# A change to a kernel

A Trainium2 kernel in raw Bass. Each change is traced through the code before it is run; then its result is given, and at the end why.

## The inputs

From the reference program:

~~~python
kernel_name = 'mk_audio_tower_d2_tok_audfeat512_r4_4d01a3'
~~~

The reference program's inputs, by name, type and shape:

~~~text
x: float32 [16, 750, 128]
L0_tok_kernel: float32 [3, 128, 384]
L0_attn_q_w: float32 [128, 128]
L0_attn_kv_w: float32 [256, 128]
L0_ffn_Wg: float32 [128, 8]
L0_ffn_W1: float32 [8, 128, 256]
L0_ffn_b1: float32 [8, 256]
L0_ffn_W2: float32 [8, 256, 128]
L0_ffn_b2: float32 [8, 128]
L1_attn_W_in: float32 [128, 512]
L1_attn_b_in: float32 [512]
L1_attn_Wq: float32 [64, 32]
L1_attn_Wk: float32 [64, 32]
L1_attn_Wv: float32 [64, 64]
L1_attn_W_out: float32 [512, 128]
L1_attn_b_out: float32 [128]
L1_ffn_gate_w: float32 [8, 128]
L1_ffn_gate_b: float32 [8]
L1_ffn_sw1: float32 [2, 512, 128]
L1_ffn_sb1: float32 [2, 512]
L1_ffn_sw2: float32 [2, 128, 512]
L1_ffn_sb2: float32 [2, 128]
L1_ffn_rw1: float32 [8, 512, 128]
L1_ffn_rb1: float32 [8, 512]
L1_ffn_rw2: float32 [8, 128, 512]
L1_ffn_rb2: float32 [8, 128]
~~~

## The kernel

This version passes the check below. Parts that the changes do not touch are left out, as marked.

~~~python
from contextlib import ExitStack
import concourse.bass as bass
from concourse import mybir
F32 = mybir.dt.float32
F32R = mybir.dt.float32r
ALU = mybir.AluOpType
ACT = mybir.ActivationFunctionType
AX = mybir.AxisListType
P = 128
B = 16
T_IN = 750
WINDOW = 3
# ... lines 13 to 69 left out
def weights_and_statistics(nc, g, jobs, tag, taken):
    CHUNK, RING = 4, 4
    N = B * TILES
# ... lines 73 to 78 left out
    with ExitStack() as ctx:
# ... lines 80 to 84 left out
        diff, spread, std = sb("diff", [P, N]), sb("spread", [P, N]), sb("std", [P, N])
# ... lines 86 to 94 left out
        with nc.Block() as block:
# ... lines 96 to 130 left out
            def _(dve):
                dve.memset(eps[:, :], EPS)
                rounded = 0
                for j, (hi, lo, view, turned) in enumerate(pieces):
# ... lines 135 to 141 left out
                    for t in [] if taken else range(N * j // len(pieces), N * (j + 1) // len(pieces)):
                        dve.bn_stats(stats[:, t, :], g.h[:, t, :]).then_inc(stats_done, 1)
                if not taken:
                    dve.wait_ge(stats_done, N)
# ... lines 146 to 865 left out
def route(nc, g, logits, gates, k_tokens, k_experts, tag):
    N = B * TILES
    with ExitStack() as ctx:
        def sb(name, shape, dt=F32):
            return ctx.enter_context(nc.sbuf_tensor(f"{name}_{tag}", shape, dt))
        peak = sb("peak", [P, N])
        probs = logits
        total = sb("total", [P, N])
# ... lines 874 to 879 left out
        wins, beats = [sb(s, [P, N, E_N]) for s in ("wins", "beats")] if k_experts else (None, None)
# ... lines 881 to 884 left out
        def spread(a):
            return a[:, :].unsqueeze(2).broadcast_to([P, N, E_N])
        with nc.Block() as block:
            @block.vector
            def _(dve):
# ... lines 890 to 900 left out
                if k_experts:
                    then(dve.memset(wins[:, :, :], 0.0))
                    then(dve.memset(beats[:, :, :], 0.0))
                    for e in range(E_N):
                        one = flat[:, :, e:e + 1]
                        if e:
                            then(dve.tensor_tensor(beats[:, :, 0:e], one.broadcast_to([P, N, e]), flat[:, :, 0:e],
                                                   ALU.is_gt))
                        if e < E_N - 1:
                            then(dve.tensor_tensor(beats[:, :, e + 1:E_N], one.broadcast_to([P, N, E_N - 1 - e]),
# ... lines 911 to 951 left out
def gated_ffn(nc, g, w1_hi, w1_lo, b1, w2_hi, w2_lo, b2, shared_b2, blocks, shared, gates, out, tag):
# ... lines 953 to 971 left out
    with ExitStack() as ctx:
# ... lines 973 to 988 left out
        (centred, ready, turned, rounded, split, up_done, gelu_done, hi_done, lo_done, hid_used, gated, summed,
# ... lines 990 to 998 left out
        with nc.Block() as block:
# ... lines 1000 to 1047 left out
            def _(pe):
# ... lines 1049 to 1065 left out
                def narrow(b, slot, k):
# ... lines 1067 to 1074 left out
                    last.then_inc(hid_used, 1)
# ... lines 1076 to 1104 left out
            def _(act):
# ... lines 1106 to 1111 left out
                def step(b, slot):
                    for k in range(UP):
# ... lines 1114 to 1120 left out
                        if at_least(b, 1) or k >= RING:
                            act.wait_ge(hid_used, b * UP + (k - RING + 1))
# ... lines 1123 to 1129 left out
            def _(dve):
# ... lines 1131 to 1139 left out
                def take(b, slot, item):
                    e = item - FIRST
                    dve.wait_ge(hid_used, b * UP + (last_of(item) + 1))
# ... lines 1143 to 1315 left out
def slice_attention(nc, g, w, slots):
    with ExitStack() as ctx:
# ... lines 1318 to 1351 left out
        A, B_, C, D = range(4)
# ... lines 1353 to 1358 left out
        START = {A: 2, B_: 1, C: 1, D: 1}
        def place(job, b):
            pair, at = PLACE[job]
            if job in AHEAD:
                if isinstance(b, int) and b == 0:
                    return pair, AHEAD[job]
                return pair, b * ROUND[pair] + (START[pair] - ROUND[pair] + at)
            if isinstance(b, int) and b == B - 1:
                at = LEFT[job]
            return pair, b * ROUND[pair] + (START[pair] + at)
# ... lines 1369 to 1659 left out
def expert_records(nc, g, w, records):
    RING = 4
    LATE = 2
    pieces = [(e, side) for e in range(E_N) for side in range(2)]
    with ExitStack() as ctx:
# ... lines 1665 to 1678 left out
        with nc.Block() as block:
            @block.sync
            def _(sp):
# ... lines 1682 to 1689 left out
                for j, (e, side) in enumerate(pieces):
# ... lines 1691 to 1695 left out
                    if j >= LATE:
                        store(j - LATE)
                for j in range(len(pieces) - LATE, len(pieces)):
# ... lines 1699 to 1735 left out
def dispatch(nc, g, logits, rows, places, second, table):
    N = B * TILES
    BLOCKS_AT_MOST = -(-B * T // BLOCK)
    HALF_N = N // 2
    with ExitStack() as ctx:
# ... lines 1741 to 1746 left out
        peak, total = sb("peak", [P, N]), sb("total", [P, N])
        hot = [sb(f"hot{k}", [P, N, E_N]) for k in range(TOP)]
        top = [sb(f"top{k}", [P, N]) for k in range(TOP)]
        first = sb("first", [P, N])
        mask = sb("mask", [P, N, E_N], F32R)
        counts, upto = sb("counts", [P, N, E_N]), sb("upto", [P, E_N, N])
        ids, one_row = sb("ids", [P, E_N]), sb("one_row", [P, N])
# ... lines 1754 to 1760 left out
        place = sb("place", [P, N])
        dest = sb("dest", [P, TOP, N], I32)
# ... lines 1763 to 1765 left out
        def spread(a):
            return a[:, :].unsqueeze(2).broadcast_to([P, N, E_N])
        def along(a):
            return a[:, :].unsqueeze(1).broadcast_to([P, N, E_N])
# ... lines 1770 to 1773 left out
        with nc.Block() as block:
            @block.gpsimd
            def _(pool):
# ... lines 1777 to 1782 left out
                pool.iota(marks_i[:, :], [[BLOCK, BLOCKS_AT_MOST]], base=0, channel_multiplier=0).then_inc(made, 1)
                pool.iota(order_i[:, :], [[1, ROUTED]], base=0, channel_multiplier=0).then_inc(made, 1)
                for k in range(TOP):
                    last = pool.iota(dest[:, k, :], [[TOP * P, N]], base=k, channel_multiplier=TOP)
                last.then_inc(made, 1)
                pool.wait_ge(made, CONSTANTS)
                pool.affine_select(out=below[:, :], in_=ramp[:, :], compare_op=ALU.is_gt,
                                   fill=0.0, base=0, pattern=[[1, P]], channel_multiplier=-1).then_inc(made, 1)
                pool.affine_select(out=real[:, :], in_=real[:, :], compare_op=ALU.is_gt, fill=0.0, base=LAST,
                                   pattern=[[0, 1]], channel_multiplier=-1).then_inc(made, 1)
            @block.vector
            def _(dve):
                count = [0]
                def then(ins):
                    count[0] += 1
                    ins.then_inc(chain, 1)
                    dve.wait_ge(chain, count[0])
                then(dve.tensor_reduce(peak[:, :], flat, AX.X, ALU.max))
                then(dve.tensor_tensor(flat, flat, spread(peak), ALU.subtract))
                dve.wait_ge(exped, 1)
                then(dve.tensor_reduce(total[:, :], flat, AX.X, ALU.add))
                then(dve.reciprocal(total[:, :], total[:, :]))
                then(dve.tensor_tensor(flat, flat, spread(total), ALU.mult))
                dve.wait_ge(made, CONSTANTS + 2)
                then(dve.tensor_copy(marks[:, :], marks_i[:, :]))
                then(dve.tensor_copy(order[:, :], order_i[:, :]))
                for k in range(TOP):
                    then(dve.tensor_reduce(top[k][:, :], flat, AX.X, ALU.max))
                    then(dve.tensor_tensor(hot[k][:, :, :], flat, spread(top[k]), ALU.is_equal))
                    then(dve.tensor_tensor(hot[k][:, :, :], hot[k][:, :, :], along(ids), ALU.mult))
                    then(dve.tensor_reduce(first[:, :], hot[k][:, :, :], AX.X, ALU.min))
                    then(dve.tensor_tensor(hot[k][:, :, :], spread(first), along(ids), ALU.is_equal))
                    if k < TOP - 1:
                        then(dve.scalar_tensor_tensor(out=flat, in0=hot[k][:, :, :], scalar=-2.0, in1=flat,
                                                      op0=ALU.mult, op1=ALU.add))
                then(dve.tensor_tensor(mask[:, :, :], hot[0][:, :, :], hot[1][:, :, :], ALU.add))
                part = mask[:, (TILES - 1) * B:N, :]
                dve.tensor_scalar(part, part.bitcast(F32), real[:, :], None, ALU.mult).then_inc(masked, 1)
                dve.wait_ge(counted, 1)
                then(dve.tensor_copy(counts[:, :, :].rearrange("p (h n) e -> p h (n e)", h=2), in_all[:, :, 0:HALF_N * E_N]))
                for e in range(E_N):
                    last = dve.tensor_tensor_scan(upto[:, e, :], one_row[:, :], counts[:, :, e], 0.0, ALU.mult, ALU.add)
                then(last)
                then(dve.tensor_tensor(over[:, :, :], upto[:, :, N - 1:N].broadcast_to([P, E_N, BLOCKS_AT_MOST]),
                                       marks[:, :].unsqueeze(1).broadcast_to([P, E_N, BLOCKS_AT_MOST]), ALU.is_gt))
                then(dve.tensor_reduce(blocks[:, :], over[:, :, :], AX.X, ALU.add))
                then(dve.tensor_tensor_scan(ends[:, :], one_row[:, 0:E_N], blocks[:, :], 0.0, ALU.mult, ALU.add))
                then(dve.tensor_tensor(base[:, :], ends[:, :], blocks[:, :], ALU.subtract))
                then(dve.tensor_scalar(base[:, :], base[:, :], float(BLOCK), None, ALU.mult))
                then(dve.tensor_tensor(counts[:, :, :], upto[:, :, :].rearrange("p e n -> p n e"), counts[:, :, :],
                                       ALU.subtract))
                then(dve.tensor_tensor(counts[:, :, :], counts[:, :, :], along(base), ALU.add))
                halves = counts[:, :, :].rearrange("p (h n) e -> p h (n e)", h=2)
                then(dve.tensor_tensor(halves, in_tile[:, :, 0:HALF_N * E_N], halves, ALU.add))
                for k in range(TOP):
                    then(dve.tensor_tensor(hot[k][:, :, :], hot[k][:, :, :], counts[:, :, :], ALU.mult))
                    then(dve.tensor_reduce(place[:, :], hot[k][:, :, :], AX.X, ALU.add))
                    then(dve.tensor_copy(by_batch(places[:, k, :]), by_tile(place[:, :])))
                dve.tensor_copy(rows[:, :, P].bitcast(I32), dest[:, 0, :])
                dve.tensor_copy(by_batch(rows[:, :, P + 1]), by_tile(top[0][:, :]))
                dve.tensor_copy(second[:, 0, :].bitcast(I32), dest[:, 1, :])
                then(dve.tensor_copy(by_batch(second[:, 1, :]), by_tile(top[1][:, :])))
                then(dve.tensor_tensor(passed[:, :, :], order[:, :].unsqueeze(2).broadcast_to([P, ROUTED, E_N]),
                                       ends[:, :].unsqueeze(1).broadcast_to([P, ROUTED, E_N]), ALU.is_ge))
                then(dve.tensor_reduce(owner[:, :], passed[:, :, :], AX.X, ALU.add))
                then(dve.tensor_scalar(owner[:, :], owner[:, :], float(E_N - 1), None, ALU.min))
                dve.tensor_copy(table[:, :], owner[:, :])
            @block.scalar
            def _(act):
                act.wait_ge(chain, 2)
                act.activation(flat, flat, ACT.Exp).then_inc(exped, 1)
            @block.tensor
            def _(pe):
                pe.wait_ge(masked, 1)
                pe.wait_ge(made, CONSTANTS + 2)
                for h in range(2):
                    cols = mask[:, h * HALF_N:(h + 1) * HALF_N, :].rearrange("p n e -> p (n e)")
                    pe.matmul(in_tile[:, h, 0:HALF_N * E_N], below[:, :], cols, start=True, stop=True)
                    last = pe.matmul(in_all[:, h, 0:HALF_N * E_N], every[:, :], cols, start=True, stop=True)
                last.then_inc(counted, 1)
# ... lines 1863 to 1869 stand in the diff
    sizes = [(SHARED if kind == "shared" else 1) * UNIT for kind, _ in chunks]
    starts = [sum(sizes[:m]) for m in range(len(chunks))]
    ENDS = sum(sizes)
    chunk_of = [m for m, size in enumerate(sizes) for _ in range(size)]
# ... lines 1874 to 1880 stand in the diff
        def sb(name, shape, dt=F32):
            return ctx.enter_context(nc.sbuf_tensor(f"m_{name}", shape, dt))
        def ps(name, shape):
            return ctx.enter_context(nc.psum_tensor(f"m_{name}", shape, F32))
        sem = semaphores(nc, ctx, "_x")
        weights = sb("weights", [P, WEIGHTS, REC], F32R)
        row_in = sb("row_in", [P, ROWS_IN, SUB, RECORD])
        y_hi, y_lo = sb("hi", [P, 2, BLOCK], F32R), sb("lo", [P, 2, BLOCK], F32R)
        hid = sb("hid", [P, RING, BLOCK])
        hid_hi, hid_lo = sb("hid_hi", [P, RING, BLOCK], F32R), sb("hid_lo", [P, RING, BLOCK], F32R)
        made = sb("made", [P, 2, BLOCK])
        gated = sb("gated", [P, 2, SUB, P])
        turn, back = ps("turn", [P, SUB, P]), ps("back", [P, SUB, P])
        up = [ps(f"up{k}", [P, BLOCK]) for k in range(UPS)]
        down = [ps(f"down{k}", [P, BLOCK]) for k in range(2)]
        turned, rounded, split, up_done, gelu_done, hi_done, lo_done, hid_used = (
            sem(s) for s in ("turned", "rounded", "split", "up_done", "gelu_done", "hi_done", "lo_done", "hid_used"))
        kept, turned_back, returned, scattered, renamed, summed, added = (
            sem(s) for s in ("kept", "turned_back", "returned", "scattered", "renamed", "summed", "added"))
        weights_in = [sem(f"weights_in{k}") for k in range(WEIGHTS)]
        rows_in = [sem(f"rows_in{k}") for k in range(ROWS_IN)]
        sent = [sem(f"sent{k}") for k in range(ROWS_IN)]
        pair_in = [sem(f"pair_in{k}") for k in range(WEIGHTS)]
        stored = sem("stored")
        def up_weights(m, k, part):
            kind, i = chunks[m]
            if kind == "shared":
                return (w1_hi, w1_lo)[part][:, k, :]
            return weights[:, i % WEIGHTS, part * HID_E + k * P:part * HID_E + (k + 1) * P]
        def down_weights(m, k, part):
            kind, i = chunks[m]
            if kind == "shared":
                return (w2_hi, w2_lo)[part][:, k, :]
            return weights[:, i % WEIGHTS, (2 + part) * HID_E + k * P:(2 + part) * HID_E + (k + 1) * P]
        def up_bias(m, k):
            kind, i = chunks[m]
            if kind == "shared":
                return b1[:, 0, k:k + 1]
            return weights[:, i % WEIGHTS, 4 * HID_E + k:4 * HID_E + k + 1].bitcast(F32)
        def pair_of(b):
            return weights[:, b % WEIGHTS, 0:TILES * TOP * P].bitcast(F32).rearrange("p (c k d) -> p c k d", c=TILES, k=TOP)
        def down_bias(m):
            kind, i = chunks[m]
            if kind == "shared":
                return b2
            return weights[:, i % WEIGHTS, 4 * HID_E + UNIT:4 * HID_E + UNIT + 1].bitcast(F32)
        with nc.Block() as block:
            @block.sync
            def _(sp):
                def fetch_rows(i):
                    if i >= ROWS_IN:
                        sp.wait_ge(sent[i % ROWS_IN], 16 * SUB * (i // ROWS_IN))
                    sp.dma_start(row_in[:, i % ROWS_IN, :, :],
                                 slots[i * BLOCK:(i + 1) * BLOCK, :].rearrange("(p q) d -> p q d", q=SUB)
                                 ).then_inc(rows_in[i % ROWS_IN], 16)
                def fetch_weights(i):
                    if i >= WEIGHTS:
                        sp.wait_ge(kept, routed_at[i - WEIGHTS] + 1)
                    owner = sp.value_load(table[0:1, i:i + 1], min_val=0, max_val=E_N - 1)
                    sp.dma_start(weights[:, i % WEIGHTS, :].bitcast(F32),
                                 records[bass.ds(owner, 1), :, :].rearrange("o p c -> (o p) c")
                                 ).then_inc(weights_in[i % WEIGHTS], 16)
                for i in range(WEIGHTS):
                    fetch_weights(i)
                sp.wait_ge(scattered, 16 * TOP * N)
                for i in range(AHEAD):
                    fetch_rows(i)
                for i in range(ROUTED):
                    if i + AHEAD < ROUTED:
                        fetch_rows(i + AHEAD)
                    if i + WEIGHTS < ROUTED:
                        fetch_weights(i + WEIGHTS)
                def fetch_pair(b):
                    first, whole = b * TILES * P * TOP, (TILES - 1) * P * TOP
                    if b >= WEIGHTS:
                        sp.wait_ge(added, b - WEIGHTS + 1)
                    sp.dma_start(pair_of(b)[:, 0:TILES - 1, :, :].rearrange("p c k d -> p c (k d)"),
                                 sums[first:first + whole, :].rearrange("(c p k) d -> p c (k d)", p=P, k=TOP)
                                 ).then_inc(pair_in[b % WEIGHTS], 16)
                    sp.dma_start(pair_of(b)[0:LAST, TILES - 1, :, :].rearrange("p k d -> p (k d)"),
                                 sums[first + whole:first + whole + LAST * TOP, :].rearrange("(p k) d -> p (k d)", k=TOP)
                                 ).then_inc(pair_in[b % WEIGHTS], 16)
                def store(b):
                    sp.wait_ge(added, b + 1)
                    sp.dma_start(out[b, 0:(TILES - 1) * P, :].rearrange("(c p) d -> p c d", p=P),
                                 g.h[:, b * TILES:(b + 1) * TILES - 1, :]).then_inc(stored, 16)
                    sp.dma_start(out[b, (TILES - 1) * P:T, :], g.h[0:LAST, (b + 1) * TILES - 1, :]).then_inc(stored, 16)
                for k in range(ROWS_IN):
                    sp.wait_ge(sent[k], 16 * SUB * len(range(k, ROUTED, ROWS_IN)))
                sp.wait_ge(kept, routed_at[ROUTED - 1] + 1)
                for b in range(WEIGHTS):
                    fetch_pair(b)
                for b in range(B):
                    store(b)
                    if b + WEIGHTS < B:
                        fetch_pair(b + WEIGHTS)
                sp.wait_ge(stored, 32 * B)
            @block.gpsimd
            def _(pool):
                for k in range(TOP):
                    if k:
                        pool.wait_ge(scattered, 16 * N * k)
                        pool.tensor_copy(rows[:, :, P:P + 1], second[:, 0, :].unsqueeze(2)).then_inc(renamed, 1)
                        pool.tensor_copy(rows[:, :, P + 1:P + 2], second[:, 1, :].unsqueeze(2)).then_inc(renamed, 1)
# ... lines 1985 to 1990 stand in the diff
                for i in range(ROUTED):
                    pool.wait_ge(returned, routed_at[i] + 1)
                    for q in range(SUB):
                        pool.indirect_dma_start(out=sums, out_offset=bass.IndirectOffsetOnAxis(
                            ap=row_in[:, i % ROWS_IN, q, P:P + 1].bitcast(U32), axis=0),
                            in_=gated[:, i % 2, q, :], in_offset=None,
                            bounds_check=TOP * N * P - 1, oob_is_err=False).then_inc(sent[i % ROWS_IN], 16)
                for b in range(B):
                    pool.wait_ge(pair_in[b % WEIGHTS], 32 * (b // WEIGHTS + 1))
                    pool.wait_ge(returned, shared_at[((b + 1) * TILES - 1) // SUB] + 1)
                    h = g.h[:, b * TILES:(b + 1) * TILES, :]
                    pool.tensor_tensor(h, h, pair_of(b)[:, :, 0, :], ALU.add).then_inc(summed, 1)
            @block.tensor
            def _(pe):
                def turn_rows(m):
                    kind, i = chunks[m]
                    if kind == "routed":
                        pe.wait_ge(rows_in[i % ROWS_IN], 16 * (i // ROWS_IN + 1))
                    if m:
                        pe.wait_ge(split, m)
                    for q in range(SUB):
                        src = rows[:, i * SUB + q, 0:P] if kind == "shared" else row_in[:, i % ROWS_IN, q, 0:P]
                        last = pe.transpose(turn[:, q, :], src, g.ident[:, :])
                    last.then_inc(turned, 1)
                def widen(f):
                    m = chunk_of[f]
                    kind, i = chunks[m]
                    if f == starts[m]:
                        pe.wait_ge(split, m + 1)
                        if kind == "routed":
                            pe.wait_ge(weights_in[i % WEIGHTS], 16 * (i // WEIGHTS + 1))
                    if f >= UPS:
                        pe.wait_ge(gelu_done, f - UPS + 1)
                    for j, (part, y) in enumerate([(0, y_hi), (0, y_lo), (1, y_hi)]):
                        last = pe.matmul(up[f % UPS][:, :], up_weights(m, f - starts[m], part), y[:, m % 2, :],
                                         start=(j == 0), stop=(j == 2))
                    last.then_inc(up_done, 1)
                def narrow(f):
                    m = chunk_of[f]
                    pe.wait_ge(lo_done, f + 1)
                    if f == starts[m] and m >= 2:
                        pe.wait_ge(kept, m - 1)
                    for j, (part, x) in enumerate([(0, hid_hi), (0, hid_lo), (1, hid_hi)]):
                        last = pe.matmul(down[m % 2][:, :], down_weights(m, f - starts[m], part), x[:, f % RING, :],
                                         start=(f == starts[m] and j == 0), stop=(f == last_of(m) and j == 2))
                    last.then_inc(hid_used, 1)
                def turn_back(m):
                    pe.wait_ge(kept, m + 1)
                    if m:
                        pe.wait_ge(returned, m)
                    for q in range(SUB):
                        last = pe.transpose(back[:, q, :], made[:, m % 2, q * P:(q + 1) * P], g.ident[:, :])
                    last.then_inc(turned_back, 1)
                turn_rows(0)
                for f in range(ENDS):
                    m = chunk_of[f]
                    widen(f)
                    if f >= LAG:
                        narrow(f - LAG)
                    if f == starts[m] + sizes[m] - TURN and m + 1 < len(chunks):
                        turn_rows(m + 1)
                    if f >= BACK + 1 and f - BACK - 1 == last_of(chunk_of[f - BACK - 1]):
                        turn_back(chunk_of[f - BACK - 1])
                for f in range(ENDS - LAG, ENDS):
                    narrow(f)
                for m in range(chunk_of[ENDS - BACK - 2] + (ENDS - BACK - 2 == last_of(chunk_of[ENDS - BACK - 2])),
                               len(chunks)):
                    turn_back(m)
            @block.scalar
            def _(act):
                def round_hid(f):
                    act.wait_ge(gelu_done, f + 1)
                    if f >= RING:
                        act.wait_ge(hid_used, f - RING + 1)
                    act.copy(hid_hi[:, f % RING, :], hid[:, f % RING, :]).then_inc(hi_done, 1)
                for f in range(ENDS):
                    m = chunk_of[f]
                    act.wait_ge(up_done, f + 1)
                    if f >= RING:
                        act.wait_ge(lo_done, f - RING + 1)
                    act.activation(hid[:, f % RING, :], up[f % UPS][:, :], ACT.Gelu, bias=up_bias(m, f - starts[m])
                                   ).then_inc(gelu_done, 1)
                    if f:
                        round_hid(f - 1)
                round_hid(ENDS - 1)
            @block.vector
            def _(dve):
                def split_rows(m):
                    dve.wait_ge(turned, m + 1)
                    if m >= 2:
                        dve.wait_ge(up_done, starts[m - 1])
                    flat = turn[:, :, :].rearrange("p q d -> p (q d)")
                    dve.tensor_copy(y_hi[:, m % 2, :], flat).then_inc(rounded, 1)
                    dve.wait_ge(rounded, m + 1)
                    dve.tensor_tensor(y_lo[:, m % 2, :], flat, y_hi[:, m % 2, :].bitcast(F32), ALU.subtract
                                      ).then_inc(split, 1)
                def split_hid(f):
                    dve.wait_ge(hi_done, f + 1)
                    dve.tensor_tensor(hid_lo[:, f % RING, :], hid[:, f % RING, :], hid_hi[:, f % RING, :].bitcast(F32),
                                      ALU.subtract).then_inc(lo_done, 1)
                def keep(m):
                    dve.wait_ge(hid_used, last_of(m) + 1)
                    if m >= 2:
                        dve.wait_ge(turned_back, m - 1)
                    dve.tensor_scalar(made[:, m % 2, :], down[m % 2][:, :], down_bias(m), None, ALU.add).then_inc(kept, 1)
                def give_back(m):
                    kind, i = chunks[m]
                    dve.wait_ge(turned_back, m + 1)
                    if kind == "shared":
                        h = g.h[:, i * SUB:(i + 1) * SUB, :]
                        dve.tensor_tensor(h, back[:, :, :], h, ALU.add).then_inc(returned, 1)
                        return
                    if i >= 2:
                        dve.wait_ge(sent[(i - 2) % ROWS_IN], 16 * SUB * ((i - 2) // ROWS_IN + 1))
                    dve.tensor_tensor(gated[:, i % 2, :, :], back[:, :, :],
                                      row_in[:, i % ROWS_IN, :, P + 1:P + 2].broadcast_to([P, SUB, P]), ALU.mult
                                      ).then_inc(returned, 1)
                def add_pair(b):
                    dve.wait_ge(summed, b + 1)
                    h = g.h[:, b * TILES:(b + 1) * TILES, :]
                    dve.tensor_tensor(h, h, pair_of(b)[:, :, 1, :], ALU.add).then_inc(added, 1)
                split_rows(0)
# ... lines 2113 to 2120 stand in the diff
                        split_rows(m + 2)
                    if f >= EVAC and f - EVAC == last_of(chunk_of[f - EVAC]):
                        keep(chunk_of[f - EVAC])
                    if f >= BACK and f - BACK == last_of(chunk_of[f - BACK]):
# ... lines 2125 to 2131 stand in the diff
    BLOCKS = SHARED * UNIT
    with ExitStack() as ctx:
        def sb(name, shape, dt=F32):
            return ctx.enter_context(nc.sbuf_tensor(name, shape, dt))
        records = nc.dram_tensor("e_records", (E_N, P, REC), F32, kind="Internal").ap()
        sums = nc.dram_tensor("e_sums", (TOP * N * P, P), F32, kind="Internal").ap()
        expert_records(nc, g, w, records)
        w1_hi, w1_lo = sb("e_w1_hi", [P, BLOCKS, P], F32R), sb("e_w1_lo", [P, BLOCKS, P], F32R)
        w2_hi, w2_lo = sb("e_w2_hi", [P, BLOCKS, P], F32R), sb("e_w2_lo", [P, BLOCKS, P], F32R)
        b1 = sb("e_b1", [P, 1, BLOCKS])
        shared_b2 = sb("e_sb2", [P, 1, SHARED])
        rows = sb("e_rows", [P, N, RECORD])
        places = sb("e_places", [P, TOP, N], U32)
        second = sb("e_second", [P, TOP, N])
        table = sb("e_table", [P, ROUTED], I32)
        with ExitStack() as inner:
            gate_bias = inner.enter_context(nc.sbuf_tensor("e_gate_b", [P, E_N], F32))
            wg_hi = inner.enter_context(nc.sbuf_tensor("e_wg_hi", [P, 1, WIDE], F32R))
            wg_lo = inner.enter_context(nc.sbuf_tensor("e_wg_lo", [P, 1, WIDE], F32R))
            logits = inner.enter_context(nc.sbuf_tensor("e_logits", [P, TILES, B, E_N], F32))
            ups = [(w1_hi[:, e * UNIT:(e + 1) * UNIT, :], w1_lo[:, e * UNIT:(e + 1) * UNIT, :],
                    w["L1_ffn_sw1"][e].rearrange("(j f) d -> f j d", f=P), True) for e in range(SHARED)]
            downs = [(w2_hi[:, e * UNIT:(e + 1) * UNIT, :], w2_lo[:, e * UNIT:(e + 1) * UNIT, :],
                      w["L1_ffn_sw2"][e].rearrange("d (j f) -> d j f", f=P), True) for e in range(SHARED)]
            weights_and_statistics(nc, g, [
                (wg_hi[:, :, AT:AT + E_N], wg_lo[:, :, AT:AT + E_N], w["L1_ffn_gate_w"].rearrange("e (o d) -> e o d", o=1), True),
                *ups, *downs,
                (shared_b2[:, :, :], None, w["L1_ffn_sb2"].rearrange("e (o d) -> e o d", o=1), True),
                (b1[:, :, :], None, w["L1_ffn_sb1"].rearrange("e (j o f) -> (e j) o f", o=1, f=P), True)], "e", True)
            load_small(nc, [
                (gate_bias[:, :], w["L1_ffn_gate_b"].unsqueeze(0).broadcast_to([P, E_N]), None)], "e")
            with nc.Block() as block:
                @block.vector
                def _(dve):
                    dve.tensor_tensor(shared_b2[:, :, 0], shared_b2[:, :, 0], shared_b2[:, :, 1], ALU.add)
            router_logits(nc, g, wg_hi, wg_lo, gate_bias, logits, "e", rows)
            dispatch(nc, g, logits, rows, places, second, table)
        experts(nc, g, records, slots, sums, rows, places, second, table, w1_hi, w1_lo, w2_hi, w2_lo, b1,
                shared_b2[:, 0, 0:1], out)
def audio_tower(nc, w, out):
    with ExitStack() as ctx:
        g = Shared()
        g.h = ctx.enter_context(nc.sbuf_tensor("h", [P, B * TILES, P], F32))
        g.mean = ctx.enter_context(nc.sbuf_tensor("mean", [P, B * TILES], F32))
        g.rstd = ctx.enter_context(nc.sbuf_tensor("rstd", [P, B * TILES], F32))
        g.stats = ctx.enter_context(nc.sbuf_tensor("stats", [P, B * TILES, 6], F32))
        constants(nc, ctx, g)
        quasi_recurrent(nc, g, w["x"], w["L0_tok_kernel"])
        cross_attention(nc, g, w)
        expert_choice(nc, g, w)
        slots = nc.dram_tensor("e_slots", (ROUTED * BLOCK, RECORD), F32, kind="Internal").ap()
        slice_attention(nc, g, w, slots)
        mixture(nc, g, w, slots, out)
_INS = ['x', 'L0_tok_kernel', 'L0_attn_q_w', 'L0_attn_kv_w', 'L0_ffn_Wg', 'L0_ffn_W1', 'L0_ffn_b1', 'L0_ffn_W2',
        'L0_ffn_b2', 'L1_attn_W_in', 'L1_attn_b_in', 'L1_attn_Wq', 'L1_attn_Wk', 'L1_attn_Wv', 'L1_attn_W_out',
        'L1_attn_b_out', 'L1_ffn_gate_w', 'L1_ffn_gate_b', 'L1_ffn_sw1', 'L1_ffn_sb1', 'L1_ffn_sw2', 'L1_ffn_sb2',
        'L1_ffn_rw1', 'L1_ffn_rb1', 'L1_ffn_rw2', 'L1_ffn_rb2']
def kernel(**inputs):
    import numpy as _np
    import concourse.bacc as _bacc
    from concourse import mybir as _mybir
    from concourse.bass_utils import run_bass_kernel_spmd as _run
    nc = _bacc.Bacc("TRN2", target_bir_lowering=False, num_devices=1)
    arrays, aps = {}, {}
    for name in _INS:
        a = _np.ascontiguousarray(inputs[name])
        arrays[f"in_{name}_dram"] = a
        aps[name] = nc.dram_tensor(f"in_{name}_dram", a.shape, _mybir.dt.from_np(a.dtype), kind="ExternalInput").ap()
    out = nc.dram_tensor("out_0_dram", (B, T, P), _mybir.dt.float32, kind="ExternalOutput").ap()
    audio_tower(nc, aps, out)
    r = _run(nc, [arrays], core_ids=[0])
    return r.results[0]["out_0_dram"]
~~~

## The check

Each version is built for the chip and then run in the instruction-level simulator with its race detector on. The run must end, and the outputs must be finite and agree with the reference within bounds. A version can fail by a data race, a semaphore race, a deadlock, NaN or inf, wrong values, a read of memory that it has not written, or a refusal by the build. The simulator fills memory that was never written with NaN and refuses most reads of bytes that still belong to an earlier tile. The race detector takes semaphore waits and drains, with what follows from them, as order. Queue order serves between TensorE's matmuls and transposes, except in the row-tile case below; on another engine it does not order a compute instruction's write after an earlier compute instruction's read, whatever the distance. It also counts as data races, when nothing orders them, two engines on one PSUM bank and 32-partition quadrant, reads included; two matmuls from different row tiles of one tiling mode into one bank and quadrant; and two Pool instructions in which different Q7 cores both read or both write the same 16 partitions, the cores being counted from each operand's start partition. A wait on an engine's compute instruction covers its earlier compute instructions. Most reads of SBUF or PSUM bytes last written under another tensor's name are refused, padding included.

## Change 1, to the kernel above

~~~diff
--- before.py
+++ after.py
@@ -1863,7 +1863,7 @@
 def experts(nc, g, records, slots, sums, rows, places, second, table, w1_hi, w1_lo, w2_hi, w2_lo, b1, b2, out):
     N = B * TILES
     CHUNKS = N // SUB
-    EARLY = 21
+    EARLY = 24
     LAG, RING, UPS, WEIGHTS, ROWS_IN, AHEAD = 3, 4, 4, 4, 6, 4
     chunks = ([("shared", j) for j in range(EARLY)] + [("routed", i) for i in range(ROUTED)] +
               [("shared", j) for j in range(EARLY, CHUNKS)])
@@ -1874,7 +1874,7 @@
     shared_at = {j: m for m, (kind, j) in enumerate(chunks) if kind == "shared"}
     routed_at = {i: m for m, (kind, i) in enumerate(chunks) if kind == "routed"}
     EVAC, BACK, TURN = 1, 4, 4
-    LATE = starts[shared_at[EARLY]] + 10
+    START = 4
     def last_of(m):
         return starts[m] + sizes[m] - 1
     with ExitStack() as ctx:
@@ -1985,6 +1985,8 @@
                         pool.wait_ge(renamed, 2)
                     for n in range(N):
                         top = ROWS[n % TILES]
+                        if n + N * k >= START:
+                            pool.wait_ge(hid_used, n + N * k - START + 1)
                         pool.indirect_dma_start(out=slots, out_offset=bass.IndirectOffsetOnAxis(
                             ap=places[0:top, k, n:n + 1], axis=0), in_=rows[0:top, n, :], in_offset=None
                             ).then_inc(scattered, 16)
@@ -2113,8 +2115,6 @@
                 for f in range(ENDS):
                     m = chunk_of[f]
                     split_hid(f)
-                    if f >= LATE and (f - LATE) % 2 == 0:
-                        add_pair((f - LATE) // 2)
                     if f == starts[m] + sizes[m] - TURN - 1 and m + 1 < len(chunks):
                         split_rows(m + 1)
                     elif f == last_of(m) and m + 2 < len(chunks) and sizes[m + 1] == TURN:
@@ -2125,7 +2125,7 @@
                         give_back(chunk_of[f - BACK])
                 keep(len(chunks) - 1)
                 give_back(len(chunks) - 1)
-                for b in range((ENDS - LATE + 1) // 2, B):
+                for b in range(B):
                     add_pair(b)
 def mixture(nc, g, w, slots, out):
     N = B * TILES
~~~

### Trace

1. The hunks in order.
 - `EARLY` goes from 21 to 24. It alters `chunks`, `starts`, `shared_at` and `routed_at`, and through them every wait value and the `m % 2` parities of `y_hi`, `made` and `down`.
 - `LATE` goes and `START = 4` comes.
 - Pool gains `wait_ge(hid_used, n + N * k - START + 1)` before scatters to `slots`.
 - The DVE loop loses the interleaved `add_pair`.
 - The tail becomes `for b in range(B): add_pair(b)`.

2. The constants stand in left-out lines, so they are fixed from printed ones.
 - `shared_b2[:, :, 0]` plus `[:, :, 1]` gives SHARED = 2. `hot[0]`, `hot[1]` and `second` give TOP = 2.
 - T near 750 gives TILES = 6, N = 96 and LAST near 110. The split of the count matmul into halves of `HALF_N * E_N` agrees with an N too large for one bank.
 - `turn` and `back` of [P, SUB, P], with eight tensors filling PSUM, allow at most BLOCK = 512 and SUB = 4; these are the likely values, so CHUNKS = 24.
 - `sizes[m + 1] == TURN` with TURN = 4 fits routed chunks of UNIT = 4, and shared chunks are 8. A UNIT of 2 would put `starts[m] + sizes[m] - TURN` before a routed chunk's start, so its successor would never be turned.

3. Does EARLY = 24 break the chunk list? `range(EARLY, CHUNKS)` is empty, so the list is 24 shared chunks and then the routed ones. `starts[23]` = 184 and `starts[24]` = 192. The old `shared_at[EARLY]` would raise a KeyError at 24, but that line is removed. Every shared j is still a key for the Pool wait `shared_at[((b + 1) * TILES - 1) // SUB] + 1`; b = 15 gives j = 23. Closed.

4. Does moving `add_pair` starve anything? SP's `fetch_pair(b)` for b >= 4 waits `added` >= b - 3. `store(b)` waits `added` >= b + 1, and `store(0)` comes before `fetch_pair(4)`. SP reaches them only after every `sent` and the last `kept`. DVE reaches the tail after its last `give_back`, and Pool's sum b needs `pair_in` and `returned`, both produced earlier. `dve.wait_ge(summed, b + 1)` then orders the two adds on `g.h`. No cycle is found here.

5. The new Pool wait, with scatter index s = n + 96k.
 - s = 0 to 3: no wait.
 - s = 4: `hid_used` >= 1.
 - s = 96: `hid_used` >= 93, after `wait_ge(scattered, 1536)`, which counts scatters already issued.
 - s = 190: `hid_used` >= 187.
 - s = 191, the last: `hid_used` >= 188.
 `hid_used` is incremented only by `narrow`, once per f in order, so the wait values themselves are unambiguous. The question is whether PE can reach 188 without the scatters being complete.

6. What depends on the scatters? SP runs `sp.wait_ge(scattered, 16 * TOP * N)`, which is 3072, or all 192 scatters. Only then does it issue `fetch_rows(0)`, which increments `rows_in[0]`. On PE, `turn_rows(24)` is the first routed chunk (i = 0) and runs `pe.wait_ge(rows_in[0], 16)`.

7. PE by hand near the end of chunk 23. The loop body begins with `widen(f)`, then `narrow(f - LAG)` with LAG = 3, then `turn_rows(m + 1)` when `f == starts[m] + sizes[m] - TURN`.
 - f = 4: `narrow(1)`, `hid_used` 2, then `turn_rows(1)`, which is shared and needs no rows fetch.
 - f = 187: `narrow(184)`, `hid_used` 185. The turn condition is 184 + 8 - 4 = 188, so nothing turns.
 - f = 188: `widen(188)`, `narrow(185)`, `hid_used` 186, then `turn_rows(24)`, which blocks on `rows_in[0]` >= 16.
 `narrow(186)` and `narrow(187)` stand behind it in PE's program at f = 189 and 190. The wait holds the PE stream, so `hid_used` stays at 186.

8. Pool at `hid_used` = 186: s = 189 needs 186 and is issued. s = 190 needs 187 and blocks. `scattered` can reach at most 190 * 16 = 3040, below 3072. SP never fetches rows, `rows_in[0]` stays 0, and PE never issues `narrow(186)`. The cycle is Pool on `hid_used`, PE on `rows_in[0]`, SP on `scattered`.

9. Could another party raise a count? ACT and DVE do not increment `hid_used`. `scattered` is raised only by the Pool scatters. `fetch_weights(0..3)` on SP come earlier and do not touch `rows_in`. The cycle therefore holds on any schedule. It also holds if CHUNKS exceeds 24, since the first routed chunk is number 24 either way. Before the change Pool did not wait on PE, so this edge did not exist.

10. Does a race come first? The new wait only adds order to the scatters. Pool's `rows` copies touch columns P and P+1 while PE's shared transposes read `0:P`. Shared `give_back` writes `g.h` as before. Nothing printed gives an earlier fault.

11. Weighing: the three-engine cycle is certain given the derived sizes, missing by two counts (186 against 188). The other hunks close. The forecast is a hang during the shared phase, before the first routed chunk.

Verdict before the run: it deadlocks (chance of passing: 4 in 100).

### Result

The version deadlocked.

~~~text
DeadlockException: Deadlock detected!
simulate(): machine quiescent with 5 timeline(s) still parked — deadlock:
  Core 0: PE waits for SP, SP waits for PL, PL waits for PE.
  The program has branches, so an instruction said to be still to come may never run.
  Core 0: PE is stuck at I-19665 (EventSemaphore, just before kernel.py:2015): rows_in0_x (Sem164) is 0 and must be >= 16. SP I-15398 (DMACopy, kernel.py:1933) would add 16, but SP is stuck at it; 8 more instructions would add to it.
  Core 0: SP is stuck at I-15398 (DMACopy, kernel.py:1933): scattered_x (Sem156) is 3040 and must be >= 3072. PL I-17115 (DMACopy, kernel.py:1990) would add 16, but comes 1 instruction after I-17114, where PL is stuck; 1 more instruction would add to it.
  Core 0: PL is stuck at I-17114 (RegisterMove, just before kernel.py:1990): hid_used_x (Sem152) is 186 and must be >= 187. PE I-19683 (Matmult, kernel.py:2036) would add 1, but comes 15 instructions after I-19665, where PE is stuck; 221 more instructions would add to it.
  Core 0: DVE is stuck at I-25300 (EventSemaphore, just before kernel.py:2085): turned_x (Sem145) is 24 and must be >= 25. PE I-19669 (Matmult, kernel.py:2015) would add 1, but comes 4 instructions after I-19665, where PE is stuck; 53 more instructions would add to it.
  Core 0: ACT is stuck at I-23376 (EventSemaphore, just before kernel.py:2073): up_done_x (Sem148) is 189 and must be >= 190. PE I-19679 (Matmult, kernel.py:2027) would add 1, but comes 12 instructions after I-19665, where PE is stuck; 218 more instructions would add to it.
~~~

## Trying a fix

Steps 6 to 8 found this cycle. PE stops on `rows_in0_x` at 0, SP holds `scattered_x` 3040 against 3072, and Pool holds `hid_used_x` 186 against 187. The last scatter, s = 191, must need at most 186, so `START` must be at least 6.

~~~diff
--- before.py
+++ after.py
@@ -1875,5 +1875,5 @@
     routed_at = {i: m for m, (kind, i) in enumerate(chunks) if kind == "routed"}
     EVAC, BACK, TURN = 1, 4, 4
-    START = 4
+    START = 6
     def last_of(m):
         return starts[m] + sizes[m] - 1
~~~

The last scatter now waits for 191 - 6 + 1 = 186, the count PE posts in `narrow(185)` just before `turn_rows(24)`. That count needs neither SP nor Pool, so all 192 scatters issue and `scattered` reaches 3072. The margin is zero, but the order is fixed. The risk left is the new list end: the last chunks are routed, and the DVE and PE tails there never ran. Traced by hand, both close. Chance of passing: 89 in 100.

The patched version passed the check.

The run confirms that with `START = 6` the wait, the build and the new list end pass the check; the patched version was not run on a chip. The patch cures the fault and keeps the pacing. It gives up two counts of it: each paced scatter may issue two blocks sooner, and two more go unpaced. Capping the value in `pool.wait_ge(hid_used, ...)` would mend it too. No run tested the other hunks alone.

## Why change 1 failed

The deciding rule comes from the code: no scatter that SP counts before its first `fetch_rows` may need more blocks than PE can finish before it waits for those rows. Before the change nothing tied the scatters to PE's progress, so they ran to their end whatever PE waited for.

A chip would hang too, since the Trainium skill lists an unsatisfiable set of semaphore waits as a cause of hangs.

The trace in hindsight. The forecast of the trace was right. Steps 7 and 8 decided it, by running PE up to its blocking wait and comparing the count reached there with what the last scatters need. Step 1 goes too far with "every wait value": the count in `sp.wait_ge(scattered, 16 * TOP * N)`, for one, does not depend on `EARLY`. Nothing later rests on that phrase.

The message also shows `up_done` 189 and `turned` 24, as step 7's order implies.

Step 2 inferred SHARED, TOP, TILES (and through it N), SUB and UNIT from printed lines, because the definitions of SHARED, TOP, TILES, SUB and UNIT are left out. The totals in the message settle that doubt for the product of TOP and N, which is 192, and agree with the 8-block shared chunk.

The failing run bears out steps 3 and 10 as far as it goes: the build ended without a KeyError, and the deadlock was reported with no race before it. Step 4 is not tested by that run, which stops before the pair fetches. The patched version keeps those hunks and passes, which supports all three steps.

To carry over. When a wait is added to pace one engine by another's progress counter, find each wait of the other engine that depends on the paced work, and the value its counter can reach before that wait. No part of the paced work that such a wait needs may demand more than that value.
